# Decoder layer with three attentions, layer norms and routed experts

A Trainium2 kernel in raw Bass, and a series of changes to it. Each change is traced through the code, then its result is given.

For each of eight batch items, `attentions` runs a relu-feature linear attention and a layer norm, then self- and cross-attention over 16 heads, a second layer norm and a gate that picks one expert per row. Sync loads inputs and heads and stores staged operands, the tensor engine fills four PSUM tiles in turn, and the scalar, vector and gpsimd engines evacuate, normalise and add biases. `experts` sorts rows into 24 tiles of 256 by indirect stores, runs each tile through its expert's two weight matrices with double-buffered loads, gathers the rows back and normalises them. Explicit semaphores order the engines and transfers; many are given a starting count so that the first trip's waits pass.

## The inputs

The reference program's inputs, by name, type and shape:

~~~text
x: float32 [8, 512, 256]
ctx_512: float32 [8, 1024, 128]
L0_attn_W_qkv: float32 [256, 3072]
L0_attn_RF: float32 [16, 64, 64]
L0_attn_W_out: float32 [1024, 256]
L0_attn_b_out: float32 [256]
L0_xattn_Wk: float32 [256, 256]
L0_xattn_bk: float32 [256]
L0_xattn_Wq: float32 [256, 256]
L0_xattn_bq: float32 [256]
L0_xattn_Wv: float32 [256, 256]
L0_xattn_bv: float32 [256]
L0_xattn_Wck: float32 [128, 256]
L0_xattn_bck: float32 [256]
L0_xattn_Wcq: float32 [256, 256]
L0_xattn_bcq: float32 [256]
L0_xattn_Wcv: float32 [128, 256]
L0_xattn_bcv: float32 [256]
L0_xattn_Wp: float32 [256, 256]
L0_xattn_bp: float32 [256]
L0_ffn_gate_w: float32 [8, 256]
L0_ffn_gate_b: float32 [8]
L0_ffn_w1: float32 [8, 1024, 256]
L0_ffn_b1: float32 [8, 1024]
L0_ffn_w2: float32 [8, 256, 1024]
L0_ffn_b2: float32 [8, 256]
~~~

## The kernel

This version passes the check below. Parts that the changes do not touch are left out, as marked.

~~~python
import numpy as np
import concourse.bass as bass
from concourse import mybir
from contextlib import ExitStack
F32 = mybir.dt.float32
F32R = mybir.dt.float32r
BF16 = mybir.dt.bfloat16
I32 = mybir.dt.int32
U32 = mybir.dt.uint32
ALU = mybir.AluOpType
ACT = mybir.ActivationFunctionType
AX = mybir.AxisListType
P = 128
B, T, C = 8, 512, 256
NT = T // P
KC = C // P
LH, LD = 16, 64
LR = LH * LD
NPAIR = LH // 2
XH, XD = 16, 16
TC_, CC = 1024, 128
NTC = TC_ // P
E, HID = 8, 1024
NHC = HID // P
LN_EPS = 1e-5
STAB = 1e-6
SCALE = float(1.0 / np.sqrt(XD))
NEG = -1e30
KROW = 4 * XD
MROW = KROW
VW = XD + 1
JOBS = [("kf0", "D"), ("qf0", "A"), ("kf1", "D"), ("qf1", "A"), ("kf2", "D"), ("qf2", "A"), ("kf3", "D"),
# ... lines 33 to 37 left out
NJ = len(JOBS)
JN = {name: n for n, (name, _) in enumerate(JOBS)}
ACT_AT = {name: sum(w in "AB" for _, w in JOBS[:n + 1]) for n, (name, w) in enumerate(JOBS)}
DVE_AT = {name: sum(w in "DB" for _, w in JOBS[:n + 1]) for n, (name, w) in enumerate(JOBS)}
N_ACT, N_DVE = ACT_AT["gate"], DVE_AT["gate"]
STAGED = ["kc0", "kc1", "k", "q", "qc"]
STORES = {"kc0": 1, "kc1": 1, "k": 2, "q": 2, "qc": 2}
NSB = 3 + 2 * NT
SELF_MAX = [[(3, 0)], [(2, 0), (0, 384)], [(1, 0)]]
NE_ = 2 + NTC // 2
SELF_EXP = [[(0, 0), (1, 512), (3, 896)], [(2, 0)]]
S_PLAN = [3, 2, 2, 2, 2, 0]
HS = 4
HG = 4
# ... lines 52 to 71 left out
ORDER = heads_order()
RING = [e for e in ORDER if e[0] in ("bank", "maxima", "turn")]
RING_AT = {e: n for n, e in enumerate(RING)}
NRING, NRED = len(RING), sum(e[0] != "maxima" for e in RING)
RED_AT = {e: sum(f[0] != "maxima" for f in RING[:n + 1]) for n, e in enumerate(RING)}
WCOLS = 2 * 512
TILE = 256
TH = TILE // P
NTILE = -(-(B * T + E * (TILE - 1)) // TILE) // 2 * 2
MAXT = B * T // TILE
assert NTILE * TILE >= B * T + E * (TILE - 1) - (TILE - 1)
def decoder(nc, x, xT, ctxT, wqkT, wv_l, rf, w_out, b_out, wk, bk, wq, bq, wv, bv, wck, bck, wcq, bcq,
            wcv, bcv, wp, bp, gate_wT, gate_b, w1T, b1p, w2T, b2, ident_d, mask_qk, mask_kq, sel_d,
            tri_d, iota_d, out, nb=B):
    x2d = nc.dram_tensor("x2d", [B * T, C], F32, kind="Internal").ap()
    xs = nc.dram_tensor("xs", [NTILE, TILE, C], F32, kind="Internal").ap()
    ys = nc.dram_tensor("ys", [NTILE, TILE, C], F32, kind="Internal").ap()
    with nc.sbuf_tensor("onehot", [P, B * NT, E], F32) as onehot:
# ... lines 90 to 93 left out
def attentions(nc, x, xT, ctxT, wqkT, wv_l, rf, w_out, b_out, wk, bk, wq, bq, wv, bv, wck, bck,
               wcq, bcq, wcv, bcv, wp, bp, gate_wT, gate_b, ident_d, mask_qk, mask_kq, sel_d,
               onehot, x2d, xs, nb):
    scr_k = nc.dram_tensor("scr_k", [2, C, T + TC_], F32, kind="Internal").ap()
    scr_q = nc.dram_tensor("scr_q", [2, C, 2 * T], F32, kind="Internal").ap()
    ctx = ExitStack()
    with ctx:
        def sb(name, shape, dt=F32):
            return ctx.enter_context(nc.sbuf_tensor(name, shape, dt))
        def sem(name):
            return ctx.enter_context(nc.semaphore(name))
# ... lines 105 to 147 left out
        rhl = sb("rhl", [P, NT, 2 * LH], F32R)
        rT = sb("rT", [2 * LH, T], F32R)
        xb = sb("xb", [P, NT, C])
        r_s = sb("r_s", [P, NT, C])
        cstage = r_s[:, 0, :]
        stats = sb("stats", [P, NT, 6])
        mv = sb("mv", [P, 4, NT])
        zero1 = sb("zero1", [P, 1])
        nwt = sb("nwt", [P, 5, NT])
        nwi = sb("nwi", [P, 2, NT], I32)
        x1 = sb("x1", [P, NT, C])
        x1T = sb("x1T", [P, KC, T])
        va = sb("va", [P, NT, XH, VW])
        vca = sb("vca", [P, NTC, XH, VW])
        hk = [sb(f"hk{i}", [P, T + TC_], F32R) for i in range(HS)]
        hq = [sb(f"hq{i}", [P, 2 * T], F32R) for i in range(HS)]
        mpad = sb("mpad", [P, NT, P])
        cmax = sb("cmax", [P, NT, 2])
# ... lines 166 to 173 left out
        ps = [ctx.enter_context(nc.psum_tensor(f"ps{i}", [P, WCOLS], F32)) for i in range(4)]
# ... lines 175 to 186 left out
        s_st = {n: sem(f"s_st_{n}") for n in STAGED}
        s_hl = [sem(f"s_hl{i}") for i in range(HS)]
        s_zero = sem("s_zero")
        s_sc = sem("s_sc")
        s_red = sem("s_red")
        s_max = sem("s_max")
        s_mrow = sem("s_mrow")
        s_st2 = sem("s_st2")
        s_exp = sem("s_exp")
        s_av = sem("s_av")
        s_keep = sem("s_keep")
        s_ys = sem("s_ys")
        s_pace = sem("s_pace")
        s_zx = sem("s_zx")
        s_x2 = sem("s_x2")
        def cur(b, per, k):
            return b * per + (per + k)
        block = ctx.enter_context(nc.Block())
        LOADS = 23
        xs_flat = xs.rearrange("t r c -> (t r c)").rearrange("(p n) -> p n", p=P)
        NZ = xs_flat.shape[1] // (NPAIR * P)
        @block.sync
        def _(sp):
            def const(dst, src):
                sp.dma_start(dst, src).then_inc(s_const, 16)
            const(wqkT_s, wqkT.rearrange("(j p) c -> p j c", p=P))
            const(ident[:], ident_d)
            const(cstage[:, 0:P], mask_qk)
            const(cstage[:, P:2 * P], mask_kq)
            const(wvl[:], wv_l.rearrange("(k p) r -> p k r", p=P))
            const(wo[:], w_out.rearrange("(j p) c -> p j c", p=P))
            for dst, src in ((wq_s, wq), (wk_s, wk), (wcq_s, wcq), (wv_s, wv), (wp_s, wp)):
                const(dst[:], src.rearrange("(k p) c -> p k c", p=P))
            const(wck_s[:], wck)
            const(wcv_s[:], wcv)
            const(gw_s[:], gate_wT.rearrange("(k p) e -> p k e", p=P))
            for n, src in enumerate((bk, bck, bq, bcq)):
                sp.dma_start(bias_c[:, n, :], src.rearrange("(k p) -> p k", p=P),
                             allow_slow_non_contiguous=True).then_inc(s_const, 16)
            for dst, src in ((bo_bc, b_out), (bp_bc, bp), (bv_bc, bv), (bcv_bc, bcv), (gb_bc, gate_b)):
                const(dst[:], src.rearrange("(a c) -> a c", a=1).broadcast_to([P, dst.shape[1]]))
            sp.dma_start(sel_f, sel_d).then_inc(s_sel, 16)
            sp.wait_ge(s_setup, 1)
            rf_v = rf.rearrange("(j a) d r -> a d j r", a=2)
            sp.dma_start(rfbd[0:LD, :, 0:LD], rf_v[0]).then_inc(s_rf, 16)
            sp.dma_start(rfbd[LD:P, :, LD:P], rf_v[1]).then_inc(s_rf, 16)
            def load_x(b):
                sp.dma_start(x_s[:], x[b].rearrange("(i p) c -> p i c", p=P)).then_inc(s_x, 16)
                sp.dma_start(xT_s[:], xT[b].rearrange("(k p) t -> p k t", p=P)).then_inc(s_x, 16)
                sp.dma_start(ctxT_s[:], ctxT[b]).then_inc(s_x, 16)
# ... lines 237 to 240 left out
            def store(name, stg, scr, cols, m0, nm, b):
                sp.wait_ge(s_dve, cur(b, N_DVE, DVE_AT[name]))
                w = (cols.stop - cols.start)
                for m in range(nm):
                    src = stage[:, stg, :, m * w:(m + 1) * w]
                    dst = scr[:, (m0 + m) * P:(m0 + m + 1) * P, cols].rearrange("w r t -> r w t")
                    sp.dma_start(dst, src).then_inc(s_st[name], 16)
            def load_head(b, h):
                i = h % HS
                sp.wait_ge(s_zero, cur(b, XH, h - HS + 1))
                sp.sem_inc(s_pace, 1)
                sp.wait_ge(s_st2, cur(b, XH * NE_, (h - HS + 1) * NE_))
                sp.sem_inc(s_pace, 1)
                for w in range(2):
                    sp.dma_start(hk[i][32 * w:32 * w + 32, :].bitcast(F32),
                                 scr_k[:, h * XD:(h + 1) * XD, :]).then_inc(s_hl[i], 16)
                    for d in range(2):
                        sp.dma_start(hq[i][32 * w + 16 * d:32 * w + 16 * d + 16, :].bitcast(F32),
                                     scr_q[w, h * XD:(h + 1) * XD, :]).then_inc(s_hl[i], 16)
            with sp.Fori(0, nb) as b:
                store("kc0", 0, scr_k, slice(T, T + TC_), 0, 1, b)
                store("kc1", 1, scr_k, slice(T, T + TC_), 1, 1, b)
                store("k", 0, scr_k, slice(0, T), 0, 2, b)
                store("q", 1, scr_q, slice(0, T), 0, 2, b)
                store("qc", 0, scr_q, slice(T, 2 * T), 0, 2, b)
                following = sp.snap((b + 1) % nb)
                for n in STAGED:
                    sp.wait_ge(s_st[n], (b + 1) * (16 * STORES[n]))
                    sp.sem_inc(s_pace, 1)
                for h in range(XH):
                    load_head(b, h)
                    if h == 3:
                        sp.wait_ge(s_xb, cur(b, 2, 1))
                        sp.sem_inc(s_pace, 1)
                        sp.wait_ge(s_tile, cur(b, NJ, JN["v"] + 1))
                        sp.sem_inc(s_pace, 1)
                        load_x(following)
                sp.wait_ge(s_ln, cur(b, 2, 2))
                sp.sem_inc(s_pace, 1)
                sp.dma_start(x2d[b].rearrange("(i p) c -> p i c", p=P), x1[:]).then_inc(s_x2, 16)
            sp.wait_ge(s_x2, nb * 16)
            sp.wait_ge(s_x, (nb + 1) * 48)
        @block.gpsimd
        def _(pool):
            pool.sem_inc(s_xb, 2)
            pool.sem_inc(s_zero, XH)
            pool.wait_ge(s_const, 16 * LOADS)
            pool.wait_ge(s_setup, 2)
            with pool.Fori(0, nb) as b:
                pool.wait_ge(s_x, (b + 1) * 48)
                pool.wait_ge(s_dve, cur(b, N_DVE, DVE_AT["proj"] - N_DVE))
                for i in range(NT):
                    last = nc.gpsimd.tensor_tensor(xb[:, i, :], x_s[:, i, :], bo_bc[:], ALU.add)
                last.then_inc(s_xb, 1)
                pool.wait_ge(s_ln, cur(b, 2, 1))
                for i in range(NT):
                    last = nc.gpsimd.tensor_tensor(xb[:, i, :], x1[:, i, :], bp_bc[:], ALU.add)
                last.then_inc(s_xb, 1)
                pool.wait_ge(s_xb, cur(b, 2, 2))
                for h in range(XH):
                    pool.wait_ge(s_st2, cur(b, XH * NE_, (h + 1) * NE_))
                    z = zero1[MROW:MROW + 1, :].broadcast_to([1, 2 * T])
                    nc.gpsimd.tensor_tensor(hq[h % HS][MROW:MROW + 1, :], z, z, ALU.add).then_inc(s_zero, 1)
                    pool.wait_ge(s_zero, cur(b, XH, h + 1))
        @block.tensor
        def _(pe):
            mm, tr = nc.tensor.matmul, nc.tensor.transpose
            pe.sem_inc(s_tile, NJ)
            pe.sem_inc(s_sc, NRING)
            pe.sem_inc(s_st2, XH * NE_)
            pe.sem_inc(s_av, XH * NE_)
            pe.wait_ge(s_const, 16 * LOADS)
            pe.wait_ge(s_rf, 32)
            for n in range(4):
# ... lines 315 to 318 left out
                last.then_inc(s_wprod, 1)
            def job(b, name, fill, act=None, dve=None):
                n = JN[name]
                prev = n - 4 if n >= 4 else max(m for m in range(NJ) if m % 4 == n % 4)
# ... lines 323 to 342 left out
            def score_bank(b, h, n):
                if n == 0:
                    pe.wait_ge(s_hl[h % HS], (b * (XH // HS) + (h // HS + 1)) * (6 * 16))
                    pe.wait_ge(s_zero, cur(b, XH, h - HS + 1))
                pb = ring_bank(b, ("bank", h, n))
                hk_, hq_ = hk[h % HS], hq[h % HS]
# ... lines 349 to 358 left out
            def maxima_row(b, h):
                pb = ring_bank(b, ("maxima", h, 0))
                pe.wait_ge(s_max, cur(b, XH, h + 1))
                for i in range(NT):
                    last = tr(pb[:, i * P:(i + 1) * P], mpad[:, i, :], ident[:])
                last.then_inc(s_sc, 1)
# ... lines 365 to 399 left out
            def turn_results(b, g, w):
                pb = ring_bank(b, ("turn", g, w))
                pe.wait_ge(s_keep, cur(b, XH // HG, g + 1))
                for i in range(NT):
                    last = tr(pb[:, i * P:(i + 1) * P], ykeep[:, w, i * P:(i + 1) * P], ident[:])
                last.then_inc(s_sc, 1)
            with pe.Fori(0, nb) as b:
                pe.wait_ge(s_x, (b + 1) * 48)
                pe.wait_ge(s_setup, 2)
                def kfeat(i):
                    def fill(t):
                        for half in range(2):
                            for c in range(KC):
                                last = mm(t[:, half * 512:(half + 1) * 512], xT_s[:, c, i * P:(i + 1) * P],
                                          wkf[:, c, half * 512:(half + 1) * 512], start=c == 0, stop=c == KC - 1)
                        return last
# ... lines 416 to 429 left out
                    def fill(t):
                        for half in range(2):
                            for i in range(NT):
                                last = mm(t[:, half * 512:(half + 1) * 512], x_s[:, i, m * P:(m + 1) * P],
                                          phik[:, i, half * 512:(half + 1) * 512], start=i == 0, stop=i == NT - 1)
                        return last
# ... lines 436 to 438 left out
                def fsum(t):
                    for j in range(NPAIR):
                        for i in range(NT):
                            last = mm(t[:, j:j + 1], phik[:, i, j * P:(j + 1) * P], onescol[:],
                                      start=i == 0, stop=i == NT - 1)
                    return last
                job(b, "ksum", fsum)
                def kvprod(t):
                    for j in range(NPAIR):
                        for c in range(KC):
                            last = mm(t[:, j * P:(j + 1) * P], wvl[:, c, j * P:(j + 1) * P],
                                      g_s[:, c, j * P:(j + 1) * P], start=c == 0, stop=c == KC - 1)
                    return last
                job(b, "kv", kvprod, act="g0", dve="g1")
                def normprod(t):
                    for i in range(NT):
                        for j in range(NPAIR):
                            last = mm(t[:, i * LH:(i + 1) * LH], phiq[:, j, i * P:(i + 1) * P],
                                      ksbd[:, j * LH:(j + 1) * LH], start=j == 0, stop=j == NPAIR - 1)
                    return last
                job(b, "norm", normprod, act="qf3", dve="ksum")
                def mprod(k):
                    def fill(t):
                        for a in range(4):
                            j = 4 * k + a
                            last = mm(t[:, a * C:(a + 1) * C], kvbd[:, j, :], wo[:, j, :], start=True, stop=True)
                        return last
                    return fill
                job(b, "m0", mprod(0), act="kv")
                job(b, "m1", mprod(1))
                def rturn(t):
                    for i in range(NT):
                        last = tr(t[0:2 * LH, i * P:(i + 1) * P], rhl[:, i, :].bitcast(F32), ident[:])
                    return last
                job(b, "rT", rturn, dve="norm")
                def spread(k):
                    def fill(t):
                        for a in range(2):
                            last = mm(t[:, a * T:(a + 1) * T], sel[:, 2 * k + a, :], rT[:], start=True, stop=True)
                        return last
                    return fill
                for k in range(4):
                    job(b, f"bc{k}", spread(k), act="rT")
                def attn(t):
                    for i in range(NT):
                        for j in range(NPAIR):
                            last = mm(t[:, i * C:(i + 1) * C], phiq[:, j, i * P:(i + 1) * P], m_s[:, j, :],
                                      start=j == 0, stop=j == NPAIR - 1)
                    return last
                job(b, "attn", attn, act="m1", dve="bc3")
                def vcprod(k):
                    def fill(t):
                        for a in range(4):
                            last = mm(t[:, a * C:(a + 1) * C], ctxT_s[:, (4 * k + a) * P:(4 * k + a + 1) * P],
                                      wcv_s[:], start=True, stop=True)
                        return last
                    return fill
                def kcprod(m):
                    def fill(t):
                        for half in range(2):
                            last = mm(t[:, half * 512:(half + 1) * 512], wck_s[:, m * P:(m + 1) * P],
                                      ctxT_s[:, half * 512:(half + 1) * 512], start=True, stop=True)
                        return last
# ... lines 502 to 505 left out
                job(b, "kc1", kcprod(1))
                def turn(src):
                    def fill(t):
                        for c in range(KC):
                            for i in range(NT):
                                last = tr(t[:, c * T + i * P:c * T + (i + 1) * P], src[:, i, c * P:(c + 1) * P], ident[:])
                        return last
                    return fill
                pe.wait_ge(s_ln, cur(b, 2, 1))
                job(b, "x1T", turn(x1))
                def proj(w):
                    def fill(t):
                        for m in range(2):
                            for c in range(KC):
                                last = mm(t[:, m * T:(m + 1) * T], w[:, c, m * P:(m + 1) * P], x1T[:, c, :],
                                          start=c == 0, stop=c == KC - 1)
                        return last
                    return fill
                def rows(src, w):
                    def fill(t):
                        for i in range(NT):
                            for c in range(KC):
                                last = mm(t[:, i * C:(i + 1) * C], src[:, c, i * P:(i + 1) * P], w[:, c, :],
                                          start=c == 0, stop=c == KC - 1)
                        return last
# ... lines 531 to 536 left out
                for kind, h, n in ORDER:
# ... lines 538 to 545 left out
                    elif kind == "turn":
                        turn_results(b, h, n)
                pe.wait_ge(s_ys, cur(b, XH // HG, XH // HG))
                job(b, "yT", turn(y_s))
                job(b, "proj", rows(yT_s, wp_s), act="yT")
                pe.wait_ge(s_ln, cur(b, 2, 2))
                job(b, "x2T", turn(x1))
                def gate(t):
                    for i in range(NT):
                        for c in range(KC):
                            last = mm(t[:, i * E:(i + 1) * E], x1T[:, c, i * P:(i + 1) * P], gw_s[:, c, :],
                                      start=c == 0, stop=c == KC - 1)
                    return last
                job(b, "gate", gate, act="x2T")
        @block.scalar
        def _(act):
# ... lines 562 to 565 left out
            with act.Fori(0, nb) as b:
                def full(name):
                    act.wait_ge(s_tile, cur(b, NJ, JN[name] + 1))
                    return ps[JN[name] % 4]
                def relu_q(i):
                    t = full(f"qf{i}")
                    nc.scalar.activation(phiq[:, 2 * i:2 * i + 2, :], t[:].rearrange("p (a t) -> p a t", a=2),
                                         ACT.Relu).then_inc(s_act, 1)
# ... lines 574 to 577 left out
                t = full("kv")
                act.wait_ge(s_setup, 2)
                act.wait_ge(s_zx, 16 * NZ)
                tv = t[:].rearrange("p (j r) -> p j r", j=NPAIR)
# ... lines 582 to 587 left out
                t = full("rT")
                nc.scalar.activation(rT[:], t[0:2 * LH, 0:T], ACT.Copy).then_inc(s_act, 1)
                def high_part(name, stg, bias_n, whole_m=None):
                    t = full(name)
                    used = {"kc0": "qc", "kc1": "q", "k": "kc0", "q": "kc1", "qc": "k"}[name]
                    back = 1 if name in ("kc0", "kc1") else 0
                    act.wait_ge(s_st[used], (b + 1 - back) * (16 * STORES[used]))
                    if whole_m is not None:
                        last = nc.scalar.activation(stage[:, stg, 0, :].bitcast(F32R), t[:], ACT.Identity,
                                                    bias=bias_c[:, bias_n, whole_m:whole_m + 1])
                    else:
                        for m in range(2):
                            last = nc.scalar.activation(stage[:, stg, 0, m * T:(m + 1) * T].bitcast(F32R),
# ... lines 601 to 643 left out
                t = full("x2T")
                nc.scalar.activation(x1T[:], t[:].rearrange("p (c t) -> p c t", c=KC), ACT.Copy).then_inc(s_act, 1)
        @block.vector
        def _(dve):
            v = nc.vector
            steps = [0]
            NSTEP = 52
            dve.sem_inc(s_dve, N_DVE)
            dve.sem_inc(s_ln, 2)
            dve.sem_inc(s_red, NRED)
            dve.sem_inc(s_max, XH)
            dve.sem_inc(s_ys, XH // HG)
            for t in (rfbd, kvbd[:]):
                v.memset(t, 0.0)
            v.memset(mpad[:], 0.0)
            v.memset(ksbd[:], 0.0)
            v.memset(onescol[:], 1.0)
            v.memset(zero1[:], 0.0)
            v.memset(onehot[:], 0.0)
            v.memset(va[:], 1.0)
            v.memset(vca[:], 1.0)
            for e in range(E):
                v.memset(rank8[:, e:e + 1], float(E - e))
            for i in range(HS):
                v.memset(hk[i][MROW:P, :].bitcast(F32), 0.0)
                v.memset(hq[i][MROW:P, :].bitcast(F32), 0.0)
            v.memset(ykeep[:], 0.0).then_inc(s_setup, 1)
            dve.wait_ge(s_setup, 1)
            for i in range(HS):
                v.memset(hk[i][MROW:MROW + 1, :].bitcast(F32), -1.0)
            dve.wait_ge(s_const, 16 * LOADS)
# ... lines 675 to 679 left out
            for n, w in enumerate((wqf, wkf)):
                for c in range(KC):
                    dve.wait_ge(s_wprod, 2 * n + c + 1)
                    last = v.tensor_copy(w[:, c, :], ps[2 * n + c][:])
            last.then_inc(s_setup, 1)
            with dve.Fori(0, nb) as b:
                def step(ins):
                    steps[0] += 1
                    ins.then_inc(s_dstep, 1)
                    dve.wait_ge(s_dstep, b * NSTEP + steps[0])
                def full(name):
                    dve.wait_ge(s_tile, cur(b, NJ, JN[name] + 1))
                    return ps[JN[name] % 4]
                for n in ("q", "qc"):
                    dve.wait_ge(s_st[n], b * (16 * STORES[n]))
                for i in range(NT):
                    t = full(f"kf{i}")
                    v.tensor_scalar(phik[:, i, :], t[:], 0.0, None, ALU.max).then_inc(s_dve, 1)
                t = full("g1")
                v.tensor_copy(g_s[:, 1, :], t[:]).then_inc(s_dve, 1)
                t = full("ksum")
                W = LH + 2
                v.tensor_copy(ksbd[0:LD, 0:7 * W + 1:W], t[0:LD, 0:NPAIR])
                v.tensor_copy(ksbd[LD:P, 1:7 * W + 2:W], t[LD:P, 0:NPAIR]).then_inc(s_dve, 1)
                t = full("norm")
                step(v.tensor_scalar(den[:], t[:, 0:NT * LH].rearrange("p (i h) -> p i h", i=NT), STAB, None, ALU.add))
                step(v.reciprocal(rden[:], den[:]))
                step(v.tensor_copy(rhl[:, :, 0:LH], rden[:]))
                v.tensor_tensor(rhl[:, :, LH:2 * LH], rden[:], rhl[:, :, 0:LH].bitcast(F32),
                                ALU.subtract).then_inc(s_dve, 1)
                for k in range(4):
                    t = full(f"bc{k}")
                    v.tensor_tensor(phiq[:, 2 * k:2 * k + 2, :], phiq[:, 2 * k:2 * k + 2, :],
                                    t[:].rearrange("p (a t) -> p a t", a=2), ALU.mult).then_inc(s_dve, 1)
                def layer_norm():
                    layer_norm_steps(v, step, r_s, x1, stats, mv, nwt, nwi, s_ln)
                t = full("attn")
                dve.wait_ge(s_xb, cur(b, 2, 1))
                v.tensor_tensor(r_s[:], t[:].rearrange("p (i c) -> p i c", i=NT), xb[:], ALU.add).then_inc(s_dve, 1)
                dve.wait_ge(s_dve, cur(b, N_DVE, DVE_AT["attn"]))
                dve.wait_ge(s_x2, b * 16)
                layer_norm()
                for k in range(2):
                    t = full(f"vc{k}")
                    for a in range(4):
                        last = v.tensor_tensor(vca[:, 4 * k + a, :, 0:XD],
                                               t[:, a * C:(a + 1) * C].rearrange("p (h d) -> p h d", h=XH),
                                               bcv_bc[:].rearrange("p (h d) -> p h d", h=XH), ALU.add)
                    last.then_inc(s_dve, 1)
                def low_part(name, stg, bias_n, whole_m=None):
                    t = full(name)
                    dve.wait_ge(s_act, cur(b, N_ACT, ACT_AT[name]))
# ... lines 732 to 764 left out
                def results(g, w):
# ... lines 766 to 769 left out
                    v.tensor_tensor(yn[:, w], tv[:, :, :, 0:XD],
                                    rec[:, w].unsqueeze(3).broadcast_to([P, NT, HG, XD]), ALU.mult).then_inc(s_red, 1)
                    if w == 1:
                        dve.wait_ge(s_red, cur(b, NRED, RED_AT["turn", g, w]))
                        v.tensor_tensor(y_s[:, :, g * HG * XD:(g + 1) * HG * XD].rearrange("p i (h d) -> p i h d", h=HG),
                                        yn[:, 0], yn[:, 1], ALU.add).then_inc(s_ys, 1)
                        dve.wait_ge(s_ys, cur(b, XH // HG, g + 1))
                for kind, h, n in RING:
                    if kind == "bank":
# ... lines 779 to 782 left out
                dve.wait_ge(s_xb, cur(b, 2, 2))
                v.tensor_tensor(r_s[:], t[:].rearrange("p (i c) -> p i c", i=NT), xb[:], ALU.add).then_inc(s_dve, 1)
                dve.wait_ge(s_dve, cur(b, N_DVE, DVE_AT["proj"]))
                layer_norm()
# ... lines 787 to 789 left out
                step(v.reduce_max(lmax[:], lg[:], AX.X))
                step(v.tensor_tensor(lw[:], lg[:], lmax[:].unsqueeze(2).broadcast_to([P, NT, E]), ALU.is_ge))
                step(v.tensor_tensor(lw[:], lw[:], rank8[:].unsqueeze(1).broadcast_to([P, NT, E]), ALU.mult))
                step(v.reduce_max(lmax[:], lw[:], AX.X))
                v.tensor_tensor(onehot[:, bass.ds(b * NT, NT), :], lw[:],
                                lmax[:].unsqueeze(2).broadcast_to([P, NT, E]), ALU.is_equal).then_inc(s_dve, 1)
            assert steps[0] == NSTEP, steps[0]
def layer_norm_steps(v, step, src, dst, stats, mv, nwt, nwi, done, n=NT):
    for i in range(n):
        last = v.bn_stats(stats[:, i, :], src[:, i, :])
    step(last)
    even, odd = stats[:, :, 1:3], stats[:, :, 4:6]
    v.tensor_tensor(mv[:, 0:2, :].rearrange("p w i -> p i w"), even, odd, ALU.add)
    step(v.tensor_tensor(mv[:, 2, :], stats[:, :, 1], stats[:, :, 4], ALU.subtract))
    v.tensor_scalar(mv[:, 0, :], mv[:, 0, :], 0.5, None, ALU.mult)
    v.tensor_scalar(mv[:, 1, :], mv[:, 1, :], 1.0 / C, LN_EPS, ALU.mult, ALU.add)
    step(v.scalar_tensor_tensor(mv[:, 3, :], mv[:, 2, :], 0.25, mv[:, 2, :], ALU.mult, ALU.mult))
    ve = nwt[:, 0, :]
    step(v.tensor_tensor(ve, mv[:, 1, :], mv[:, 3, :], ALU.add))
    step(v.tensor_scalar(nwi[:, 0, :], ve.bitcast(I32), 1, None, ALU.logical_shift_right))
    step(v.tensor_scalar(nwi[:, 1, :], nwi[:, 0, :], -1.0, float(0x5F3759DF), ALU.mult, ALU.add))
    y0 = nwi[:, 1, :].bitcast(F32)
    for k in range(4):
        a, t2, y1 = nwt[:, 1, :], nwt[:, 2, :], nwt[:, 3 + k % 2, :]
        step(v.scalar_tensor_tensor(a, y0, -0.5, y0, ALU.mult, ALU.mult))
        step(v.tensor_tensor(t2, a, ve, ALU.mult))
        step(v.scalar_tensor_tensor(y1, t2, 1.5, y0, ALU.add, ALU.mult))
        y0 = y1
    for i in range(n):
        last = v.tensor_scalar(dst[:, i, :], src[:, i, :], mv[:, 0, i:i + 1], y0[:, i:i + 1],
                               ALU.subtract, ALU.mult)
    last.then_inc(done, 1)
def experts(nc, onehot, x2d, xs, ys, w1T, b1p, w2T, b2, ident_d, tri_d, iota_d, out):
    ctx = ExitStack()
    with ctx:
        def sb(name, shape, dt=F32):
            return ctx.enter_context(nc.sbuf_tensor(name, shape, dt))
        def sem(name):
            return ctx.enter_context(nc.semaphore(name))
# ... lines 829 to 850 left out
        xinT = [sb(f"xinT{i}", [P, KC, TILE]) for i in range(2)]
        hT = [sb(f"hT{i}", [P, NHC, TILE]) for i in range(2)]
        yo = [sb(f"yo{i}", [P, TH, C]) for i in range(2)]
        rows = [sb(f"rows{i}", [P, NT, C]) for i in range(2)]
        res = [sb(f"res{i}", [P, NT, C]) for i in range(2)]
        stats = sb("e_stats", [P, NT, 6])
        mv = sb("e_mv", [P, 4, NT])
        nwt = sb("e_nwt", [P, 5, NT])
        nwi = sb("e_nwi", [P, 2, NT], I32)
        pr = ctx.enter_context(nc.psum_tensor("pr", [P, 2, 512], F32))
        px = ctx.enter_context(nc.psum_tensor("px", [P, 512], F32))
        ph = [ctx.enter_context(nc.psum_tensor(f"ph{i}", [P, 512], F32)) for i in range(2)]
        py = [ctx.enter_context(nc.psum_tensor(f"py{i}", [P, 512], F32)) for i in range(2)]
        s_c = sem("e_const")
        s_pace = sem("e_pace")
        s_x2 = sem("e_x2")
        s_one = sem("e_ones")
        s_cnt = sem("e_cnt")
        s_step = sem("e_step")
        s_route = sem("e_route")
        s_xs = sem("e_xs")
# ... lines 872 to 883 left out
        block = ctx.enter_context(nc.Block())
        NH2 = NHC // 2
        @block.sync
        def _(sp):
            for dst, src in ((ident, ident_d), (tri, tri_d), (iota, iota_d)):
                sp.dma_start(dst[:], src).then_inc(s_c, 16)
            sp.dma_start(x2s[:], x2d.rearrange("(n p) c -> p n c", p=P)).then_inc(s_x2, 16)
            sp.wait_ge(s_route, 2)
            with sp.Fori(0, NTILE // 2) as tt:
                for i in range(2):
                    t = tt * 2 + i
                    e = sp.value_load(eid[0:1, bass.ds(t, 1)], min_val=0, max_val=E - 1)
                    sp.wait_ge(s_yo, tt * 2 + (i + 1))
                    sp.sem_inc(s_pace, 1)
                    sp.dma_start(w1s[i][:], w1T[bass.ds(e, 1)].rearrange("a (k p) h -> p (a k) h", p=P)).then_inc(s_w[i], 16)
                    sp.dma_start(w2s[i][:], w2T[bass.ds(e, 1)].rearrange("a (k p) c -> p (a k) c", p=P)).then_inc(s_w[i], 16)
                    sp.dma_start(b1s[i][:], b1p[bass.ds(e, 1)].rearrange("a p k -> (a p) k")).then_inc(s_w[i], 16)
                    sp.dma_start(b2s[i][:], b2[bass.ds(e, 1)].broadcast_to([P, C])).then_inc(s_w[i], 16)
                    if i == 0:
                        sp.wait_ge(s_xs, 16 * B * NT)
                    sp.dma_start(xin[i][:], xs[bass.ds(t, 1)].rearrange("a (n p) c -> p (a n) c", p=P)).then_inc(s_w[i], 16)
            for n in range(B):
                i = n % 2
                sp.wait_ge(s_ln, n + 1)
                sp.dma_start(out[n].rearrange("(i p) c -> p i c", p=P), res[i][:]).then_inc(s_out[i], 16)
            for i in range(2):
                sp.wait_ge(s_out[i], 16 * B // 2)
        @block.gpsimd
        def _(pool):
            pool.wait_ge(s_x2, 16)
            pool.wait_ge(s_route, 1)
            xs_rows = xs.rearrange("t r c -> (t r) c")
            ys_rows = ys.rearrange("t r c -> (t r) c")
            for j in range(B * NT):
                nc.gpsimd.indirect_dma_start(
                    xs_rows, bass.IndirectOffsetOnAxis(slot[:, j:j + 1], 0), x2s[:, j, :], None,
                    bounds_check=NTILE * TILE - 1).then_inc(s_xs, 16)
            for i in range(2):
                pool.wait_ge(s_ys[i], 16 * NTILE // 2)
            for n in range(B):
                if n >= 2:
                    pool.wait_ge(s_r, n - 1)
                for a in range(NT):
                    j = n * NT + a
                    nc.gpsimd.indirect_dma_start(
                        rows[n % 2][:, a, :], None, ys_rows, bass.IndirectOffsetOnAxis(slot[:, j:j + 1], 0),
                        bounds_check=NTILE * TILE - 1).then_inc(s_g[n % 2], 16)
        @block.tensor
        def _(pe):
            mm, tr = nc.tensor.matmul, nc.tensor.transpose
            oh = onehot[:].rearrange("p n e -> p (n e)")
            pe.wait_ge(s_c, 48)
            pe.wait_ge(s_one, 1)
            mm(pr[:, 0, 0:B * NT * E], tri[:], oh, start=True, stop=True)
            mm(pr[:, 1, 0:B * NT * E], ones[:], oh, start=True, stop=True).then_inc(s_cnt, 1)
            pe.sem_inc(s_xt, 2)
            pe.sem_inc(s_h, 2 * NH2)
            pe.sem_inc(s_y, 2)
            with pe.Fori(0, NTILE // 2) as tt:
                for i in range(2):
                    pe.wait_ge(s_w[i], (tt + 1) * 80)
                    pe.wait_ge(s_xc, tt * 2 + (i + 1))
                    for k in range(KC):
                        for n in range(TH):
                            last = tr(px[:, k * TILE + n * P:k * TILE + (n + 1) * P], xin[i][:, n, k * P:(k + 1) * P], ident[:])
                    last.then_inc(s_xt, 1)
                    pe.wait_ge(s_xc, tt * 2 + (i + 2))
                    for c in range(NH2):
                        g = i * NH2 + c
                        pe.wait_ge(s_ha, tt * (2 * NH2) + (2 * NH2 + g - 1))
                        for a in range(2):
                            for k in range(KC):
                                last = mm(ph[g % 2][:, a * TILE:(a + 1) * TILE],
                                          w1s[i][:, k, (2 * c + a) * P:(2 * c + a + 1) * P], xinT[i][:, k, :],
                                          start=k == 0, stop=k == KC - 1)
                        last.then_inc(s_h, 1)
                    pe.wait_ge(s_ha, tt * (2 * NH2) + (2 * NH2 + (i + 1) * NH2))
                    pe.wait_ge(s_yo, tt * 2 + (i + 1))
                    for n in range(TH):
                        for c in range(NHC):
                            last = mm(py[i][:, n * C:(n + 1) * C], hT[i][:, c, n * P:(n + 1) * P], w2s[i][:, c, :],
                                      start=c == 0, stop=c == NHC - 1)
                    last.then_inc(s_y, 1)
        @block.scalar
        def _(act):
            act.sem_inc(s_xc, 1)
            act.sem_inc(s_ha, 2 * NH2)
            with act.Fori(0, NTILE // 2) as tt:
                for i in range(2):
                    act.wait_ge(s_xt, tt * 2 + (2 + i + 1))
                    nc.scalar.activation(xinT[i][:], px[:].rearrange("p (k t) -> p k t", k=KC), ACT.Copy).then_inc(s_xc, 1)
                    act.wait_ge(s_y, tt * 2 + (i + 1))
                    for c in range(NH2):
                        g = i * NH2 + c
                        act.wait_ge(s_h, tt * (2 * NH2) + (2 * NH2 + g + 1))
                        for a in range(2):
                            last = nc.scalar.activation(hT[i][:, 2 * c + a, :], ph[g % 2][:, a * TILE:(a + 1) * TILE],
                                                        ACT.Relu, bias=b1s[i][:, 2 * c + a:2 * c + a + 1])
                        last.then_inc(s_ha, 1)
                    act.wait_ge(s_yo, tt * 2 + (2 + i + 1))
                    act.dma_start(ys[bass.ds(tt * 2 + i, 1)].rearrange("a (n p) c -> p (a n) c", p=P),
                                  yo[i][:]).then_inc(s_ys[i], 16)
        @block.vector
        def _(dve):
            v = nc.vector
            steps = [0]
            def step(ins):
                steps[0] += 1
                ins.then_inc(s_step, 1)
                dve.wait_ge(s_step, steps[0])
            v.memset(ones[:], 1.0).then_inc(s_one, 1)
            dve.wait_ge(s_c, 48)
            step(v.tensor_scalar(mt[:], iota[:, 0:MAXT], float(TILE), None, ALU.mult))
            dve.wait_ge(s_cnt, 1)
            J = B * NT
            v.tensor_copy(within[:], pr[:, 0, 0:J * E].rearrange("p (n e) -> p n e", n=J))
            step(v.tensor_copy(cnt[:], pr[:, 1, 0:J * E].rearrange("p (n e) -> p n e", n=J)))
            src, k, n = cnt, 1, 0
            while k < J:
                dst = cum[n % 2]
                v.tensor_copy(dst[:, 0:k, :], src[:, 0:k, :])
                step(v.tensor_tensor(dst[:, k:J, :], src[:, k:J, :], src[:, 0:J - k, :], ALU.add))
                src, k, n = dst, 2 * k, n + 1
            total, other = src, cum[n % 2]
            step(v.tensor_tensor(big[:], mt[:].unsqueeze(1).broadcast_to([P, E, MAXT]),
                                 total[:, J - 1, :].unsqueeze(2).broadcast_to([P, E, MAXT]), ALU.is_lt))
            step(v.reduce_sum(tiles[:], big[:], AX.X))
            step(v.memset(st[0][:, 0:1], 0.0))
            step(v.tensor_copy(st[0][:, 1:E], tiles[:, 0:E - 1]))
            src, k, n = st[0], 1, 1
            while k < E:
                dst = st[n % 2]
                v.tensor_copy(dst[:, 0:k], src[:, 0:k])
                step(v.tensor_tensor(dst[:, k:E], src[:, k:E], src[:, 0:E - k], ALU.add))
                src, k, n = dst, 2 * k, n + 1
            first, firstrow = src, st[n % 2]
            step(v.tensor_scalar(firstrow[:], first[:], float(TILE), None, ALU.mult))
            step(v.tensor_tensor(other[:], total[:], cnt[:], ALU.subtract))
            step(v.tensor_tensor(other[:], other[:], within[:], ALU.add))
            step(v.tensor_tensor(other[:], other[:], firstrow[:].unsqueeze(1).broadcast_to([P, J, E]), ALU.add))
            step(v.tensor_tensor(other[:], other[:], onehot[:], ALU.mult))
            step(v.reduce_sum(slotf[:], other[:], AX.X))
            v.tensor_copy(slot[:], slotf[:]).then_inc(s_route, 1)
            step(v.tensor_tensor(eidc[:], iota[:, 0:NTILE].unsqueeze(2).broadcast_to([P, NTILE, E]),
                                 first[:].unsqueeze(1).broadcast_to([P, NTILE, E]), ALU.is_ge))
            step(v.reduce_sum(eidf[:], eidc[:], AX.X))
            v.tensor_scalar(eid[:], eidf[:], 1.0, None, ALU.subtract).then_inc(s_route, 1)
            dve.sem_inc(s_yo, 2)
            with dve.Fori(0, NTILE // 2) as tt:
                for i in range(2):
                    dve.wait_ge(s_y, tt * 2 + (2 + i + 1))
                    dve.wait_ge(s_ys[i], tt * 16)
                    v.tensor_tensor(yo[i][:], py[i][:].rearrange("p (n c) -> p n c", n=TH),
                                    b2s[i][:].unsqueeze(1).broadcast_to([P, TH, C]), ALU.add).then_inc(s_yo, 1)
            for n in range(B):
                i = n % 2
                dve.wait_ge(s_g[i], (n // 2 + 1) * NT * 16)
                if n >= 2:
                    dve.wait_ge(s_out[i], (n // 2) * 16)
                v.tensor_tensor(res[i][:], rows[i][:], x2s[:, n * NT:(n + 1) * NT, :], ALU.add).then_inc(s_r, 1)
                dve.wait_ge(s_r, n + 1)
                layer_norm_steps(v, step, res[i], res[i], stats, mv, nwt, nwi, s_ln)
                dve.wait_ge(s_ln, n + 1)
_ORDER = ("x xT ctxT wqkT wv_l rf w_out b_out wk bk wq bq wv bv wck bck wcq bcq wcv bcv wp bp "
          "gate_wT gate_b w1T b1p w2T b2 ident mask_qk mask_kq sel tri iota").split()
def kernel(**inputs):
# ... lines 1050 to 1077 left out
    for name in _ORDER:
        arrays[f"in_{name}"] = c(a[name])
        args.append(nc.dram_tensor(f"in_{name}", a[name].shape, mybir.dt.from_np(a[name].dtype), kind="ExternalInput").ap())
    args.append(nc.dram_tensor("out_0", (B, T, C), F32, kind="ExternalOutput").ap())
# ... lines 1082 to 1085 left out
~~~

## The check

Each version is built for the chip and then run in the instruction-level simulator with its race detector on. The run must end, and the outputs must be finite and agree with the reference within bounds. A version can fail by a data race (a PSUM bank conflict among them), a semaphore race, a deadlock, NaN or inf, wrong values, a read of memory that it has not written, or a refusal by the build. The simulator fills memory that was never written with NaN and refuses most reads of bytes that still belong to an earlier tile.

## Change 1, to the kernel above

~~~diff
--- before.py
+++ after.py
@@ -196,7 +196,6 @@
         s_av = sem("s_av")
         s_keep = sem("s_keep")
         s_ys = sem("s_ys")
-        s_pace = sem("s_pace")
         s_zx = sem("s_zx")
         s_x2 = sem("s_x2")
         def cur(b, per, k):
@@ -247,10 +246,11 @@
                     sp.dma_start(dst, src).then_inc(s_st[name], 16)
             def load_head(b, h):
                 i = h % HS
+                if h == 0:
+                    for n in STAGED:
+                        sp.wait_ge(s_st[n], (b + 1) * (16 * STORES[n]))
                 sp.wait_ge(s_zero, cur(b, XH, h - HS + 1))
-                sp.sem_inc(s_pace, 1)
                 sp.wait_ge(s_st2, cur(b, XH * NE_, (h - HS + 1) * NE_))
-                sp.sem_inc(s_pace, 1)
                 for w in range(2):
                     sp.dma_start(hk[i][32 * w:32 * w + 32, :].bitcast(F32),
                                  scr_k[:, h * XD:(h + 1) * XD, :]).then_inc(s_hl[i], 16)
@@ -264,19 +264,13 @@
                 store("q", 1, scr_q, slice(0, T), 0, 2, b)
                 store("qc", 0, scr_q, slice(T, 2 * T), 0, 2, b)
                 following = sp.snap((b + 1) % nb)
-                for n in STAGED:
-                    sp.wait_ge(s_st[n], (b + 1) * (16 * STORES[n]))
-                    sp.sem_inc(s_pace, 1)
                 for h in range(XH):
                     load_head(b, h)
                     if h == 3:
                         sp.wait_ge(s_xb, cur(b, 2, 1))
-                        sp.sem_inc(s_pace, 1)
                         sp.wait_ge(s_tile, cur(b, NJ, JN["v"] + 1))
-                        sp.sem_inc(s_pace, 1)
                         load_x(following)
                 sp.wait_ge(s_ln, cur(b, 2, 2))
-                sp.sem_inc(s_pace, 1)
                 sp.dma_start(x2d[b].rearrange("(i p) c -> p i c", p=P), x1[:]).then_inc(s_x2, 16)
             sp.wait_ge(s_x2, nb * 16)
             sp.wait_ge(s_x, (nb + 1) * 48)
@@ -894,7 +888,6 @@
                     t = tt * 2 + i
                     e = sp.value_load(eid[0:1, bass.ds(t, 1)], min_val=0, max_val=E - 1)
                     sp.wait_ge(s_yo, tt * 2 + (i + 1))
-                    sp.sem_inc(s_pace, 1)
                     sp.dma_start(w1s[i][:], w1T[bass.ds(e, 1)].rearrange("a (k p) h -> p (a k) h", p=P)).then_inc(s_w[i], 16)
                     sp.dma_start(w2s[i][:], w2T[bass.ds(e, 1)].rearrange("a (k p) c -> p (a k) c", p=P)).then_inc(s_w[i], 16)
                     sp.dma_start(b1s[i][:], b1p[bass.ds(e, 1)].rearrange("a p k -> (a p) k")).then_inc(s_w[i], 16)
~~~

The change drops `s_pace` from `attentions`, removes every increment of it there and of the separate `s_pace` in `experts`, and moves the `STAGED` waits into `load_head` at `h == 0`. Two things are to be checked: whether sync's adjacent waits on loop-dependent thresholds are built and held without an increment between them, and whether every load from `scr_k` and `scr_q` follows the completed stores of its iteration.

At `h == 0` sync's queue now holds five waits on `s_st[n]`, one on `s_zero` and one on `s_st2`, then the first `hk` load; other heads have two waits. Each `wait_ge` carries its own semaphore and threshold, and sync takes them in program order. Gpsimd already opens its loop this way: `pool.wait_ge(s_x, (b + 1) * 48)` stands directly before a wait on `s_dve` computed from `b`. The waits need nothing between them.

In each iteration the five `store` calls issue 1, 1, 2, 2 and 2 transfers, each adding 16 to its own `s_st[n]`, and `STORES` holds the same numbers. The threshold `(b + 1) * (16 * STORES[n])` is therefore met only when every store up to this iteration has given its full 16. The Trainium skill, on its page "DMA: Bandwidth & Descriptors", states that the full increment means the data has landed, and that a shared queue alone gives no such order. The loads of heads 0 to 15 all stand behind these waits, so each reads this iteration's `scr_k` and `scr_q`.

Verdict: it passes the check.

Result: the version passed the check.

## Change 2, on top of change 1

~~~diff
--- before.py
+++ after.py
@@ -151,8 +151,7 @@
         r_s = sb("r_s", [P, NT, C])
         cstage = r_s[:, 0, :]
         stats = sb("stats", [P, NT, 6])
-        mv = sb("mv", [P, 4, NT])
-        zero1 = sb("zero1", [P, 1])
+        mv = sb("mv", [P, NT, 2])
         nwt = sb("nwt", [P, 5, NT])
         nwi = sb("nwi", [P, 2, NT], I32)
         x1 = sb("x1", [P, NT, C])
@@ -263,13 +262,12 @@
                 store("k", 0, scr_k, slice(0, T), 0, 2, b)
                 store("q", 1, scr_q, slice(0, T), 0, 2, b)
                 store("qc", 0, scr_q, slice(T, 2 * T), 0, 2, b)
-                following = sp.snap((b + 1) % nb)
                 for h in range(XH):
                     load_head(b, h)
                     if h == 3:
                         sp.wait_ge(s_xb, cur(b, 2, 1))
                         sp.wait_ge(s_tile, cur(b, NJ, JN["v"] + 1))
-                        load_x(following)
+                        load_x((b + 1) % nb)
                 sp.wait_ge(s_ln, cur(b, 2, 2))
                 sp.dma_start(x2d[b].rearrange("(i p) c -> p i c", p=P), x1[:]).then_inc(s_x2, 16)
             sp.wait_ge(s_x2, nb * 16)
@@ -279,7 +277,6 @@
             pool.sem_inc(s_xb, 2)
             pool.sem_inc(s_zero, XH)
             pool.wait_ge(s_const, 16 * LOADS)
-            pool.wait_ge(s_setup, 2)
             with pool.Fori(0, nb) as b:
                 pool.wait_ge(s_x, (b + 1) * 48)
                 pool.wait_ge(s_dve, cur(b, N_DVE, DVE_AT["proj"] - N_DVE))
@@ -293,8 +290,7 @@
                 pool.wait_ge(s_xb, cur(b, 2, 2))
                 for h in range(XH):
                     pool.wait_ge(s_st2, cur(b, XH * NE_, (h + 1) * NE_))
-                    z = zero1[MROW:MROW + 1, :].broadcast_to([1, 2 * T])
-                    nc.gpsimd.tensor_tensor(hq[h % HS][MROW:MROW + 1, :], z, z, ALU.add).then_inc(s_zero, 1)
+                    nc.gpsimd.memset(hq[h % HS][MROW:MROW + 1, :].bitcast(F32), 0.0).then_inc(s_zero, 1)
                     pool.wait_ge(s_zero, cur(b, XH, h + 1))
         @block.tensor
         def _(pe):
@@ -641,7 +637,7 @@
         def _(dve):
             v = nc.vector
             steps = [0]
-            NSTEP = 52
+            NSTEP = 50
             dve.sem_inc(s_dve, N_DVE)
             dve.sem_inc(s_ln, 2)
             dve.sem_inc(s_red, NRED)
@@ -652,7 +648,6 @@
             v.memset(mpad[:], 0.0)
             v.memset(ksbd[:], 0.0)
             v.memset(onescol[:], 1.0)
-            v.memset(zero1[:], 0.0)
             v.memset(onehot[:], 0.0)
             v.memset(va[:], 1.0)
             v.memset(vca[:], 1.0)
@@ -792,14 +787,11 @@
     for i in range(n):
         last = v.bn_stats(stats[:, i, :], src[:, i, :])
     step(last)
-    even, odd = stats[:, :, 1:3], stats[:, :, 4:6]
-    v.tensor_tensor(mv[:, 0:2, :].rearrange("p w i -> p i w"), even, odd, ALU.add)
-    step(v.tensor_tensor(mv[:, 2, :], stats[:, :, 1], stats[:, :, 4], ALU.subtract))
-    v.tensor_scalar(mv[:, 0, :], mv[:, 0, :], 0.5, None, ALU.mult)
-    v.tensor_scalar(mv[:, 1, :], mv[:, 1, :], 1.0 / C, LN_EPS, ALU.mult, ALU.add)
-    step(v.scalar_tensor_tensor(mv[:, 3, :], mv[:, 2, :], 0.25, mv[:, 2, :], ALU.mult, ALU.mult))
+    for i in range(n):
+        last = v.bn_aggr(mv[:, i, :], stats[:, i, :])
+    step(last)
     ve = nwt[:, 0, :]
-    step(v.tensor_tensor(ve, mv[:, 1, :], mv[:, 3, :], ALU.add))
+    step(v.tensor_scalar(ve, mv[:, :, 1], LN_EPS, None, ALU.add))
     step(v.tensor_scalar(nwi[:, 0, :], ve.bitcast(I32), 1, None, ALU.logical_shift_right))
     step(v.tensor_scalar(nwi[:, 1, :], nwi[:, 0, :], -1.0, float(0x5F3759DF), ALU.mult, ALU.add))
     y0 = nwi[:, 1, :].bitcast(F32)
@@ -810,7 +802,7 @@
         step(v.scalar_tensor_tensor(y1, t2, 1.5, y0, ALU.add, ALU.mult))
         y0 = y1
     for i in range(n):
-        last = v.tensor_scalar(dst[:, i, :], src[:, i, :], mv[:, 0, i:i + 1], y0[:, i:i + 1],
+        last = v.tensor_scalar(dst[:, i, :], src[:, i, :], mv[:, i, 0:1], y0[:, i:i + 1],
                                ALU.subtract, ALU.mult)
     last.then_inc(done, 1)
 def experts(nc, onehot, x2d, xs, ys, w1T, b1p, w2T, b2, ident_d, tri_d, iota_d, out):
@@ -848,7 +840,7 @@
         rows = [sb(f"rows{i}", [P, NT, C]) for i in range(2)]
         res = [sb(f"res{i}", [P, NT, C]) for i in range(2)]
         stats = sb("e_stats", [P, NT, 6])
-        mv = sb("e_mv", [P, 4, NT])
+        mv = sb("e_mv", [P, NT, 2])
         nwt = sb("e_nwt", [P, 5, NT])
         nwi = sb("e_nwi", [P, 2, NT], I32)
         pr = ctx.enter_context(nc.psum_tensor("pr", [P, 2, 512], F32))
@@ -856,7 +848,6 @@
         ph = [ctx.enter_context(nc.psum_tensor(f"ph{i}", [P, 512], F32)) for i in range(2)]
         py = [ctx.enter_context(nc.psum_tensor(f"py{i}", [P, 512], F32)) for i in range(2)]
         s_c = sem("e_const")
-        s_pace = sem("e_pace")
         s_x2 = sem("e_x2")
         s_one = sem("e_ones")
         s_cnt = sem("e_cnt")
@@ -885,9 +876,9 @@
             sp.wait_ge(s_route, 2)
             with sp.Fori(0, NTILE // 2) as tt:
                 for i in range(2):
+                    sp.wait_ge(s_yo, tt * 2 + (i + 1))
                     t = tt * 2 + i
                     e = sp.value_load(eid[0:1, bass.ds(t, 1)], min_val=0, max_val=E - 1)
-                    sp.wait_ge(s_yo, tt * 2 + (i + 1))
                     sp.dma_start(w1s[i][:], w1T[bass.ds(e, 1)].rearrange("a (k p) h -> p (a k) h", p=P)).then_inc(s_w[i], 16)
                     sp.dma_start(w2s[i][:], w2T[bass.ds(e, 1)].rearrange("a (k p) c -> p (a k) c", p=P)).then_inc(s_w[i], 16)
                     sp.dma_start(b1s[i][:], b1p[bass.ds(e, 1)].rearrange("a p k -> (a p) k")).then_inc(s_w[i], 16)
@@ -951,7 +942,7 @@
                                           start=k == 0, stop=k == KC - 1)
                         last.then_inc(s_h, 1)
                     pe.wait_ge(s_ha, tt * (2 * NH2) + (2 * NH2 + (i + 1) * NH2))
-                    pe.wait_ge(s_yo, tt * 2 + (i + 1))
+                    pe.wait_ge(s_yo, tt * 2 + i)
                     for n in range(TH):
                         for c in range(NHC):
                             last = mm(py[i][:, n * C:(n + 1) * C], hT[i][:, c, n * P:(n + 1) * P], w2s[i][:, c, :],
~~~

The change computes layer-norm statistics with `bn_aggr`, clears the `hq` row by memset, drops gpsimd's `s_setup` wait and `following`, and reworks `s_yo` waits in `experts`. Two things are to be checked: whether the tensor engine overwrites `py[i]` only after the vector engine's previous read of it, and whether `mv` holds mean and variance where `layer_norm_steps` reads them, with `NSTEP` matching the steps.

Let t be `tt * 2 + i`. `s_yo` starts at 2 and gains 1 per tile, so the vector engine's read of `py[i]` for tile t − 2 leaves t + 1. The tensor engine's edited wait asks only for t. Sync's wait, though moved ahead of `value_load`, still asks for t + 1, and tile t's five loads on `s_w[i]` follow it. They add 5 × 16 = 80, and the tensor engine begins tile t with `pe.wait_ge(s_w[i], (tt + 1) * 80)`. It therefore reaches the `py[i]` matmuls only after loads issued behind that read have landed.

`bn_aggr` reduces the six values in `stats[:, i, :]` to the pair `mv[:, i, :]`, and `mv` is `[P, NT, 2]` in both functions. The variance is read as `mv[:, :, 1]` and the mean as `mv[:, i, 0:1]`, both behind the `step` on the last `bn_aggr`. The old function took 6 steps before its Newton loop and 12 in it; the new one takes 5 and 12. Two calls per iteration turn 52 into 50, which is `NSTEP`.

Verdict: it passes the check.

Result: the version passed the check.

## Change 3, to the kernel above

~~~diff
--- before.py
+++ after.py
@@ -209,6 +209,9 @@
         def _(sp):
             def const(dst, src):
                 sp.dma_start(dst, src).then_inc(s_const, 16)
+            sp.sem_inc(s_x2, 16)
+            for n in STAGED:
+                sp.sem_inc(s_st[n], 16 * STORES[n])
             const(wqkT_s, wqkT.rearrange("(j p) c -> p j c", p=P))
             const(ident[:], ident_d)
             const(cstage[:, 0:P], mask_qk)
@@ -265,7 +268,7 @@
                 store("qc", 0, scr_q, slice(T, 2 * T), 0, 2, b)
                 following = sp.snap((b + 1) % nb)
                 for n in STAGED:
-                    sp.wait_ge(s_st[n], (b + 1) * (16 * STORES[n]))
+                    sp.wait_ge(s_st[n], cur(b, 16 * STORES[n], 16 * STORES[n]))
                     sp.sem_inc(s_pace, 1)
                 for h in range(XH):
                     load_head(b, h)
@@ -278,7 +281,7 @@
                 sp.wait_ge(s_ln, cur(b, 2, 2))
                 sp.sem_inc(s_pace, 1)
                 sp.dma_start(x2d[b].rearrange("(i p) c -> p i c", p=P), x1[:]).then_inc(s_x2, 16)
-            sp.wait_ge(s_x2, nb * 16)
+            sp.wait_ge(s_x2, (nb + 1) * 16)
             sp.wait_ge(s_x, (nb + 1) * 48)
         @block.gpsimd
         def _(pool):
@@ -591,7 +594,7 @@
                     t = full(name)
                     used = {"kc0": "qc", "kc1": "q", "k": "kc0", "q": "kc1", "qc": "k"}[name]
                     back = 1 if name in ("kc0", "kc1") else 0
-                    act.wait_ge(s_st[used], (b + 1 - back) * (16 * STORES[used]))
+                    act.wait_ge(s_st[used], cur(b, 16 * STORES[used], (1 - back) * 16 * STORES[used]))
                     if whole_m is not None:
                         last = nc.scalar.activation(stage[:, stg, 0, :].bitcast(F32R), t[:], ACT.Identity,
                                                     bias=bias_c[:, bias_n, whole_m:whole_m + 1])
@@ -717,7 +720,7 @@
                 dve.wait_ge(s_xb, cur(b, 2, 1))
                 v.tensor_tensor(r_s[:], t[:].rearrange("p (i c) -> p i c", i=NT), xb[:], ALU.add).then_inc(s_dve, 1)
                 dve.wait_ge(s_dve, cur(b, N_DVE, DVE_AT["attn"]))
-                dve.wait_ge(s_x2, b * 16)
+                dve.wait_ge(s_x2, cur(b, 16, 0))
                 layer_norm()
                 for k in range(2):
                     t = full(f"vc{k}")
@@ -919,7 +922,7 @@
                     xs_rows, bass.IndirectOffsetOnAxis(slot[:, j:j + 1], 0), x2s[:, j, :], None,
                     bounds_check=NTILE * TILE - 1).then_inc(s_xs, 16)
             for i in range(2):
-                pool.wait_ge(s_ys[i], 16 * NTILE // 2)
+                pool.wait_ge(s_ys[i], 16 * NTILE // 2 + 16)
             for n in range(B):
                 if n >= 2:
                     pool.wait_ge(s_r, n - 1)
@@ -968,6 +971,8 @@
         def _(act):
             act.sem_inc(s_xc, 1)
             act.sem_inc(s_ha, 2 * NH2)
+            for i in range(2):
+                act.sem_inc(s_ys[i], 16)
             with act.Fori(0, NTILE // 2) as tt:
                 for i in range(2):
                     act.wait_ge(s_xt, tt * 2 + (2 + i + 1))
@@ -1032,7 +1037,7 @@
             with dve.Fori(0, NTILE // 2) as tt:
                 for i in range(2):
                     dve.wait_ge(s_y, tt * 2 + (2 + i + 1))
-                    dve.wait_ge(s_ys[i], tt * 16)
+                    dve.wait_ge(s_ys[i], tt * 16 + 16)
                     v.tensor_tensor(yo[i][:], py[i][:].rearrange("p (n c) -> p n c", n=TH),
                                     b2s[i][:].unsqueeze(1).broadcast_to([P, TH, C]), ALU.add).then_inc(s_yo, 1)
             for n in range(B):
~~~

The change gives `s_x2`, the `s_st` semaphores and `s_ys` a starting increment and raises most waits on them by that amount. Two things are to be checked: whether the vector engine's unedited wait on `s_st` for `"q"` and `"qc"`, with the waits around it, orders its writes after earlier stores, and whether each edited threshold equals the starting increment plus the transfers it must cover.

With sync's start of 32, `s_st["q"]` and `s_st["qc"]` stand at 32 + 32b once the stores of all iterations before b have landed. The vector engine still asks for 32b, which leaves the last iteration's stores open. Another chain covers them. In iteration b − 1 sync passes the `STAGED` waits before `load_x(following)`, whose three transfers bring `s_x` to (b + 1) * 48. The tensor engine opens iteration b with `pe.wait_ge(s_x, (b + 1) * 48)`, and the vector engine's first write, to `phik`, follows `full("kf0")`, a wait for tensor work of that iteration. All its writes come after those stores.

`cur(b, per, k)` is (b + 1) * per + k. With S = `16 * STORES[n]`, sync's wait becomes S + (b + 1) * S and the scalar engine's S + (b + 1 − back) * S. The `s_x2` waits become 16 + 16b and 16 + 16nb. `NTILE` is 24, so each `s_ys[i]` gets 12 stores: gpsimd asks for 192 + 16, the vector engine for 16 plus 16 per earlier trip. Every edited threshold is the start plus the same transfers as before.

Verdict: it passes the check.

Result: the version passed the check.

## Change 4, on top of change 2

~~~diff
--- before.py
+++ after.py
@@ -876,7 +876,7 @@
             sp.wait_ge(s_route, 2)
             with sp.Fori(0, NTILE // 2) as tt:
                 for i in range(2):
-                    sp.wait_ge(s_yo, tt * 2 + (i + 1))
+                    sp.wait_ge(s_yo, tt * 2 + i)
                     t = tt * 2 + i
                     e = sp.value_load(eid[0:1, bass.ds(t, 1)], min_val=0, max_val=E - 1)
                     sp.dma_start(w1s[i][:], w1T[bass.ds(e, 1)].rearrange("a (k p) h -> p (a k) h", p=P)).then_inc(s_w[i], 16)
@@ -934,7 +934,7 @@
                     pe.wait_ge(s_xc, tt * 2 + (i + 2))
                     for c in range(NH2):
                         g = i * NH2 + c
-                        pe.wait_ge(s_ha, tt * (2 * NH2) + (2 * NH2 + g - 1))
+                        pe.wait_ge(s_ha, tt * (2 * NH2) + (2 * NH2 + g - 2))
                         for a in range(2):
                             for k in range(KC):
                                 last = mm(ph[g % 2][:, a * TILE:(a + 1) * TILE],
~~~

The change lowers by one sync's `s_yo` threshold before the expert weight loads and the tensor engine's `s_ha` threshold before its writes to `ph[g % 2]`. Two things are to be checked: whether the scalar engine has finished reading `ph[g % 2]` before the matmuls overwrite it, and whether the vector engine has finished with `b2s[i]` and `py[i]` before their next writes.

`NH2` is 4, so `s_ha` starts at 8 and gains 1 per chunk the scalar engine reads. Chunk G = 8 * tt + g overwrites chunk G − 2 in `ph[g % 2]`, whose read leaves 8 + G − 1. The edited wait asks for 8 + G − 2. In tile 0 at `c` = 2 that is 8, the starting value, so `ph[0]` can be overwritten while chunk 0 is still being read. That is one fault.

`py[i]` is safe: `pe.wait_ge(s_xc, tt * 2 + (i + 2))` needs a copy that the scalar engine makes behind its `s_yo` wait for the tile before. Sync has no such cover. `s_yo` starts at 2, and the thresholds for tiles 0, 1 and 2 are now 0, 1 and 2. Sync therefore issues tile 2's load into `w1s[0]` with nothing having waited on `s_w[0]` for tile 0's load into the same bytes; `b2s[0]` fares alike. One queue does not order their writes. Past tile 0's `s_xs` wait sync meets no wait for a tile's work on its way there, while the tensor engine needs tile 0's five transfers landed before any chunk, so the `w1s[0]` race comes first.

Verdict: it fails with a data race.

Result: the version failed with a data race.

~~~text
RaceCondition: Single-core race (core 0)
WRITE(w1s0) without proper synchronization with prior op WRITE(w1s0) that updates e_w0 to 16, but this WRITE only waited on e_w0 >= 0. Both are SDMA packets (numbered per (queue, engine) ring, over the whole run, in the order their producers registered them): prior is packets on HWDGE queue of SP (qSPDynamicHW) engines 0,1,2,3,4,5,6,7,8,9,10,11,12,13,14,15 (#909 on engine 0); current is packets on HWDGE queue of SP (qSPDynamicHW) engines 0,1,2,3,4,5,6,7,8,9,10,11,12,13,14,15 (#919 on engine 0): same ring (engine 0), but no packet from #909 up to (not including) #919 carries DMB or WB, and a bi [cut]
[cut]
~~~

## Change 5, on top of change 3

~~~diff
--- before.py
+++ after.py
@@ -694,7 +694,7 @@
                     dve.wait_ge(s_tile, cur(b, NJ, JN[name] + 1))
                     return ps[JN[name] % 4]
                 for n in ("q", "qc"):
-                    dve.wait_ge(s_st[n], b * (16 * STORES[n]))
+                    dve.wait_ge(s_st[n], cur(b, 16 * STORES[n], 0))
                 for i in range(NT):
                     t = full(f"kf{i}")
                     v.tensor_scalar(phik[:, i, :], t[:], 0.0, None, ALU.max).then_inc(s_dve, 1)
~~~

The change rewrites the vector engine's wait at the top of its loop on `s_st` for `"q"` and `"qc"`, using `cur`, which raises each threshold by one iteration's stores. Two things are to be checked: whether the threshold is reachable in the first iteration from sync's starting increments alone, and whether in later iterations it equals the count left by the stores of all earlier iterations.

`cur(b, per, k)` is (b + 1) * per + k, so with `STORES` at 2 for both names the new threshold is 32b + 32. Sync's block opens with `sp.sem_inc(s_st[n], 16 * STORES[n])` for every staged name, ahead of all its loads and waits, which puts 32 on `s_st["q"]` and on `s_st["qc"]`. At b = 0 the vector engine asks for exactly 32, so it enters its first iteration without any store having run.

Each iteration `store("q", ...)` and `store("qc", ...)` issue two transfers apiece, 32 counts per semaphore. Iterations 0 to b − 1 leave 32 + 32b, which equals the threshold. Those stores hang on `s_dve` counts of earlier iterations, which the vector engine has already given. Sync itself waits in iteration b − 1 for `cur(b - 1, 32, 32)` = 32b + 32 before the head loads, so the count does arrive. The stores of iteration b, which need vector work behind this wait, are not part of the sum. The wait closes no circle and covers every earlier store.

Verdict: it passes the check.

Result: the version passed the check.

## Change 6, to the kernel above

~~~diff
--- before.py
+++ after.py
@@ -968,6 +968,8 @@
         def _(act):
             act.sem_inc(s_xc, 1)
             act.sem_inc(s_ha, 2 * NH2)
+            for i in range(2):
+                act.sem_inc(s_ys[i], 16)
             with act.Fori(0, NTILE // 2) as tt:
                 for i in range(2):
                     act.wait_ge(s_xt, tt * 2 + (2 + i + 1))
~~~

The change has the scalar engine add 16 to each `s_ys[i]` in `experts` before its loop and leaves every wait on `s_ys[i]` as it was. Two things are to be checked: whether the vector engine's `tt * 16` wait keeps `yo[i]` unwritten until its previous store has finished, and whether gpsimd's wait for `16 * NTILE // 2` covers every store to `ys` before the gathers.

Each `s_ys[i]` now starts at 16, and each store of `yo[i]` adds 16 when it completes. At `tt` = 0 the vector engine waits for 0 and writes `yo[0]`; the scalar engine then issues the store that lifts the count to 32. At `tt` = 1 the vector engine waits for `tt * 16` = 16, which the starting increment alone supplies. Its other wait, on `s_y`, shows that tile 2's matmuls are done. Those follow the scalar engine's issue of the store through `s_xc`, but issue is not completion: the Trainium skill's page "DMA: Bandwidth & Descriptors" gives the completion semaphore as the only order. The add into `yo[0]` can therefore overwrite bytes that the store is still reading.

`NTILE` is 24, so each `s_ys[i]` receives 12 stores and ends at 16 + 192 = 208. Gpsimd waits for `16 * NTILE // 2` = 192, reached with 11 stores landed, so the gathers can read `ys` before the last store of each buffer. This second fault lies behind the stores of 11 trips; the overwrite of `yo[0]` is met in the second.

Verdict: it fails with a data race.

Result: the version failed with a data race.

~~~text
RaceCondition: Single-core race (core 0)
WRITE(yo0) without proper synchronization with prior op READ(yo0) that updates e_ys0 to 32, but this WRITE only waited on e_ys0 >= 16. The prior op is SDMA packets on HWDGE queue of Activation (qActDynamicHW) engines 0,1,2,3,4,5,6,7,8,9,10,11,12,13,14,15 (#0 on engine 0).
Prior Instruction I-5439 : ACT DMACopy out=[dt.float32@ys_set:R[Activation_tmp_5437][[256, 128], [32768, 2], [1, 256]], R64[Activation_bcreg1_lo:Activation_bcreg1_hi]] in=[dt.float32@yo0_set:[[512, 128], [256, 2], [1, 256]], R64[Activation_bcreg1_lo:Activation_bcreg1_hi]] queue=qActDynamicHW mode=Copy oob_is_err=True cce_op=AluOpType.bypass single_packet=False ant_dge_precooked=True  update:S[e_ys0]+=16
[cut]
~~~
